# A change to a kernel

A Trainium2 kernel in raw Bass. Each change is traced through the code before it is run; then its result is given, and at the end why.

## The inputs

From the reference program:

~~~python
kernel_name = 'mk_xattn_ffn_d1_seqx_r8_6b2e9e'
~~~

The reference program's inputs, by name, type and shape:

~~~text
x: float32 [32, 128, 128]
ctx_1024: float32 [32, 128, 128]
L0_xattn_Wq: float32 [128, 128]
L0_xattn_bq: float32 [128]
L0_xattn_Wk: float32 [128, 128]
L0_xattn_bk: float32 [128]
L0_xattn_Wv: float32 [128, 128]
L0_xattn_bv: float32 [128]
L0_xattn_Wo: float32 [128, 128]
L0_xattn_bo: float32 [128]
L0_ffn_wqkv: float32 [2, 128, 1536]
L0_ffn_q_scale: float32 [2, 64]
L0_ffn_k_scale: float32 [2, 64]
L0_ffn_wo: float32 [2, 512, 128]
L0_ffn_ln_g: float32 [2, 128]
L0_ffn_ln_b: float32 [2, 128]
L0_ffn_w1: float32 [2, 128, 682]
L0_ffn_b1: float32 [2, 682]
L0_ffn_w2: float32 [2, 341, 128]
L0_ffn_b2: float32 [2, 128]
~~~

## The kernel

This version passes the check below. Parts that the changes do not touch are left out, as marked.

~~~python
from contextlib import ExitStack
import concourse.bass as bass
from concourse import mybir
fp32 = mybir.dt.float32
bf16 = mybir.dt.bfloat16
ALU = mybir.AluOpType
ACT = mybir.ActivationFunctionType
AX = mybir.AxisListType
LEAD = 4
class Signal:
    def __init__(self, sem, per):
        self.sem, self.per = sem, per
def after(signal, g, k=None):
    return (g + LEAD) * signal.per + (signal.per if k is None else k)
# ... lines 15 to 23 left out
def build(nc, ins, out):
    x, ctx_in = ins["x"], ins["ctx_1024"]
    NS, T, D = x.shape
    HX, DX = 16, 8
    HL, DL = 8, 64
    LAYERS = ins["L0_ffn_wqkv"].shape[0]
    INNER = HL * DL
    HID = ins["L0_ffn_w2"].shape[1]
    NJ = (HID + 127) // 128
    REST = HID - 128 * (NJ - 1)
    CH = 4
# ... lines 35 to 40 stand in the diff
    with ExitStack() as ctx:
        def sb(name, shape, dt=fp32):
            return ctx.enter_context(nc.sbuf_tensor(name, shape, dt))
        def signal(name, per=1):
            return Signal(ctx.enter_context(nc.semaphore(name)), per)
        x_all = sb("x_all", [128, NS, D])
        y_all = sb("y_all", [128, NS, D])
        ident = sb("ident", [128, 128])
        identb = sb("identb", [128, 128], bf16)
        shiftm = sb("shiftm", [128, 128])
        bandm = sb("bandm", [128, CH * 128], bf16)
        ropex = sb("ropex", [128, 2, DX])
# ... lines 53 to 59 stand in the diff
        biasx = sb("biasx", [128, 3 * D])
        box = sb("box", [128, D])
        wqkv = sb("wqkv", [128, 3 * INNER])
        wol = sb("wol", [128, INNER // 128, D])
        w1 = sb("w1", [128, 2 * HID])
        w2 = sb("w2", [128, NJ, D])
        b1 = sb("b1", [128, 2, NJ])
        lgb = sb("lgb", [128, 2])
        ctxb = sb("ctxb", [128, 2, D])
# ... lines 69 to 76 left out
        xn = sb("xn", [128, 2, D])
        hT = sb("hT", [128, 2, 2, 128])
        raw = sb("raw", [128, 2, 2, INNER])
        sq = sb("sq", [128, 2 * INNER])
        ss = sb("ss", [128, 2, 2 * HL])
        ssc = sb("ssc", [128, 2 * HL])
        rn = sb("rn", [128, 2, 2 * HL])
        t1 = sb("t1", [128, 2, 2, INNER])
# ... lines 85 to 95 stand in the diff
        oT = sb("oT", [128, INNER])
        yb = sb("yb", [128, 2, D])
        gate = sb("gate", [128, 2, NJ, 128])
        hid = sb("hid", [128, 2, NJ, 128])
        ps = ctx.enter_context(nc.psum_tensor("ps", [128, 8, 512], fp32))
        S = lambda n: ctx.enter_context(nc.semaphore(n))
        shift_zero, const_in, wx_loaded, setup_v, setup_t, setup_e = S("shift_zero"), S("const_in"), S("wx_loaded"), S("setup_v"), S("setup_t"), S("setup_e")
        x_in = [S("x_in0"), S("x_in1")]
        ctx_in_sem = [S("ctx_in0"), S("ctx_in1")]
        wl_in, wf_in, tab_ready, out_add, out_done = S("wl_in"), S("wf_in"), S("tab_ready"), S("out_add"), S("out_done")
        settled = S("settled")
        x_stat, x_mv, x_ve, x_rstd, x_norm = (signal(n) for n in ("x_stat", "x_mv", "x_ve", "x_rstd", "x_norm"))
# ... lines 108 to 116 stand in the diff
        l_yb, l_ht, l_htc = signal("l_yb"), signal("l_ht"), signal("l_htc", 2)
        l_qk, l_vp = signal("l_qk"), signal("l_vp")
        l_raw, l_sq, l_v, l_ss, l_ssc, l_rn = (signal(n) for n in ("l_raw", "l_sq", "l_v", "l_ss", "l_ssc", "l_rn"))
        l_t2, l_t1, l_add, l_rot = signal("l_t2", 2), signal("l_t1"), signal("l_add"), signal("l_rot")
        l_qkt, l_qktc = signal("l_qkt"), signal("l_qktc")
        l_s, l_max, l_sub, l_exp, l_pt, l_ptc, l_pv, l_rsum, l_o = (
            signal(n, HL // CH) for n in ("l_s", "l_max", "l_sub", "l_exp", "l_pt", "l_ptc", "l_pv", "l_rsum", "l_o"))
        l_ot, l_otc, l_wo = signal("l_ot"), signal("l_otc"), signal("l_wo")
        y_attn = signal("y_attn")
        f_yb, f_sh, f_stat, f_mv, f_ve, f_rstd = (signal(n) for n in ("f_yb", "f_sh", "f_stat", "f_mv", "f_ve", "f_rstd"))
        f_norm, f_t, f_tc, f_w1 = signal("f_norm", 2), signal("f_t"), signal("f_tc"), signal("f_w1", 2)
        f_gate, f_hid, f_w2 = signal("f_gate", NJ), signal("f_hid", NJ), signal("f_w2")
        def begin(eng, *signals):
            for s in signals:
                eng.sem_inc(s.sem, LEAD * s.per)
        def rows(j):
            return 128 if j < NJ - 1 else REST
        def bc(ap, shape):
            return ap.to_broadcast(shape)
        def settle(eng):
            eng.sem_inc(settled, 1)
# ... lines 138 to 147 stand in the diff
                eng.dma_start(wx_in[:, i, :], ins["L0_xattn_" + name]).then_inc(wx_loaded, 16)
            for dst, src in consts:
                eng.dma_start(dst, src).then_inc(const_in, 16)
            for i, name in enumerate(("bq", "bk", "bv")):
                eng.dma_start(biasx[:, i * D:(i + 1) * D],
                              ins["L0_xattn_" + name].partition_broadcast(128)).then_inc(const_in, 16)
            eng.dma_start(box[:, :], ins["L0_xattn_bo"].partition_broadcast(128)).then_inc(const_in, 16)
# ... lines 155 to 216 left out
                eng.dma_start(out[c * n:(c + 1) * n, :, :].rearrange("s t d -> t s d"),
                              x_all[:, c * n:(c + 1) * n, :]).then_inc(out_done, 16)
# ... lines 219 to 225 stand in the diff
            for i in range(4):
# ... lines 227 to 283 stand in the diff
                    mm.then_inc(x_pv.sem, 1)
                def o_T():
                    g = t - X_WEIGH
                    eng.wait_ge(x_o.sem, after(x_o, g))
                    eng.transpose(ps[:, 7, 256:384], o_sb[:, 0:128], ident[:, :]).then_inc(x_ot.sem, 1)
                def project_out():
                    g = t - X_WEIGH
                    eng.wait_ge(x_otc.sem, after(x_otc, g))
# ... lines 292 to 326 stand in the diff
            with eng.Fori(0, LAYERS) as layer:
                base = layer * NS
                def step_l(t, p, active):
                    def tokens_T():
                        g, b = base + t - L_PROJ, (p - L_PROJ) % 2
                        eng.wait_ge(l_yb.sem, after(l_yb, g))
                        eng.wait_ge(l_htc.sem, after(l_htc, g - 1))
                        eng.transpose(ps[:, 0, 0:128], yb[:, b, :], ident[:, :]).then_inc(l_ht.sem, 1)
                    def project_qk():
                        g, b = base + t - L_PROJ, (p - L_PROJ) % 2
                        eng.wait_ge(l_htc.sem, after(l_htc, g))
                        eng.wait_ge(l_sq.sem, after(l_sq, g - 1))
                        for c in range(2):
                            mm = eng.matmul(ps[:, 1 + c, :], hT[:, b, 0, :], wqkv[:, c * INNER:(c + 1) * INNER],
                                            start=True, stop=True)
                        mm.then_inc(l_qk.sem, 1)
# ... lines 343 to 348 left out
                    def qk_T():
                        g, b = base + t - L_SCORE, (p - L_SCORE) % 2
                        eng.wait_ge(l_rot.sem, after(l_rot, g))
                        eng.wait_ge(l_sub.sem, after(l_sub, g - 1))
                        for i in range(2 * INNER // 128):
                            mm = eng.transpose(ps[:, 4 + i // 4, (i % 4) * 128:(i % 4 + 1) * 128],
                                               rot[:, b, i * 128:(i + 1) * 128], ident[:, :])
                        mm.then_inc(l_qkt.sem, 1)
                    def scores():
# ... lines 358 to 361 left out
                        for h in range(HL):
# ... lines 363 to 365 left out
                            mm = eng.matmul(ps[:, 4 + c, s * 128:(s + 1) * 128], q, k,
# ... lines 367 to 369 left out
                    def prob_T(c):
                        g, b = base + t - L_WEIGH, (p - L_WEIGH) % 2
                        eng.wait_ge(l_exp.sem, after(l_exp, g, c + 1))
                        if c == 0:
                            eng.wait_ge(l_otc.sem, after(l_otc, g - 1))
                        else:
                            eng.wait_ge(y_attn.sem, after(y_attn, g - 1))
                        for h in range(c * CH, (c + 1) * CH):
                            mm = eng.transpose(ps[:, 6 + c, (h % CH) * 128:(h % CH + 1) * 128],
                                               prob[:, b, h, :], ident[:, :])
                        mm.then_inc(l_pt.sem, 1)
                    def weigh(c):
                        g, b = base + t - L_WEIGH, (p - L_WEIGH) % 2
                        eng.wait_ge(l_ptc.sem, after(l_ptc, g, c + 1))
                        if c == 0:
                            eng.wait_ge(l_v.sem, after(l_v, g))
                        for s in range(CH):
                            mm = eng.matmul(ps[:, 6 + c, s * (DL + 1):(s + 1) * (DL + 1)],
                                            probT[:, c * CH + s, :], vl[:, b, 2 * s + c, :], start=True, stop=True)
                        mm.then_inc(l_pv.sem, 1)
                    def o_T():
                        g = base + t - L_WEIGH
                        eng.wait_ge(l_o.sem, after(l_o, g))
                        for i in range(INNER // 128):
                            mm = eng.transpose(ps[:, 6, i * 128:(i + 1) * 128],
                                               o_sb[:, i * 128:(i + 1) * 128], ident[:, :])
                        mm.then_inc(l_ot.sem, 1)
                    def project_out():
# ... lines 398 to 400 left out
                        for i in range(NB):
                            mm = eng.matmul(ps[:, 7, 0:128], oT[:, i * 128:(i + 1) * 128], wol[:, i, :],
# ... lines 403 to 427 left out
                def step_f(t, p, active):
# ... lines 429 to 439 left out
                    def expand():
# ... lines 441 to 443 left out
                        for half, bank in ((1, 3 + 4 * b), (0, 2 + 4 * b)):
                            for j in range(NJ):
                                lo = half * HID + 128 * j
                                mm = eng.matmul(ps[0:rows(j), bank, j * 128:(j + 1) * 128],
                                                w1[:, lo:lo + rows(j)], hT[:, b, 0, :], start=True, stop=True)
                            mm.then_inc(f_w1.sem, 1)
                    def contract():
# ... lines 451 to 453 left out
                        for j in range(NJ):
                            k = rows(j) + (j == NJ - 1)
                            mm = eng.matmul(ps[:, 4, 0:128], hid[0:k, b, j, :], w2[0:k, j, :],
                                            start=(j == 0), stop=(j == NJ - 1))
                        mm.then_inc(f_w2.sem, 1)
# ... lines 459 to 465 left out
                        tokens_T()
                eng.wait_ge(wf_in, (layer + 1) * (16 * N_WF_IN))
# ... lines 468 to 474 stand in the diff
            def step_x(t, p, active):
                def tokens_T():
                    g, b = t - X_PROJ, (p - X_PROJ) % 2
# ... lines 478 to 528 stand in the diff
                def step_l(t, p, active):
                    def tokens_T():
# ... lines 531 to 533 left out
                        H = D // 2
                        eng.activation(hT[0:H, b, 0, :], ps[0:H, 0, 0:128], ACT.Copy).then_inc(l_htc.sem, 1)
                        eng.activation(hT[H:D, b, 0, 1:128], ps[H:D, 0, 0:127], ACT.Copy).then_inc(l_htc.sem, 1)
                    def prob_T(c):
                        g = base + t - L_WEIGH
                        eng.wait_ge(l_pt.sem, after(l_pt, g, c + 1))
                        eng.wait_ge(l_pv.sem, after(l_pv, g - 1, c + 1))
                        eng.activation(probT[:, c * CH:(c + 1) * CH, :].rearrange("p a b -> p (a b)"),
                                       ps[:, 6 + c, :], ACT.Copy).then_inc(l_ptc.sem, 1)
# ... lines 543 to 560 left out
                    def qk_T():
                        g, b = base + t - L_SCORE, (p - L_SCORE) % 2
                        eng.wait_ge(l_qkt.sem, after(l_qkt, g))
                        eng.wait_ge(l_s.sem, after(l_s, g - 2))
                        eng.activation(qkT[:, b, :], ps[:, 4:6, :].rearrange("p a b -> p (a b)"), ACT.Copy)\
                           .then_inc(l_qktc.sem, 1)
                    def exps(c):
                        g, b = base + t - L_SCORE, (p - L_SCORE) % 2
                        eng.wait_ge(l_sub.sem, after(l_sub, g, c + 1))
                        s = prob[:, b, c * CH:(c + 1) * CH, :].rearrange("p a b -> p (a b)")
                        eng.activation(s, s, ACT.Exp, scale=SCALE_L).then_inc(l_exp.sem, 1)
# ... lines 572 to 613 left out
                        tokens_T()
                eng.wait_ge(wf_in, (layer + 1) * (16 * N_WF_IN))
# ... lines 616 to 622 stand in the diff
            eng.memset(vx[:, :, :, :], 1.0).then_inc(setup_v, 1)
            eng.memset(vl[:, :, :, :], 1.0).then_inc(setup_v, 1)
            eng.memset(hid[:, :, :, :], 1.0).then_inc(setup_v, 1)
# ... lines 626 to 631 stand in the diff
            def step_x(t, p, active):
                def stats(k):
                    g, b = t - X_STAT, (p - X_STAT) % 2
                    if k == 0:
                        eng.wait_ge(x_in[b], 8 * (g - b + 2))
                        settle(eng)
                        eng.bn_stats(st[:, b, 0, :], x_all[:, bass.ds(t, 1), :]).then_inc(x_stat.sem, 1)
                    if k == 1:
                        eng.wait_ge(x_stat.sem, after(x_stat, g))
                        settle(eng)
                        eng.bn_aggr(mv[:, b, :], st[:, b, 0, :]).then_inc(x_mv.sem, 1)
                    if k == 2:
                        eng.wait_ge(x_mv.sem, after(x_mv, g))
                        eng.wait_ge(x_rstd.sem, after(x_rstd, g - 2))
                        eng.tensor_scalar(ve[:, b, :], mv[:, b, 1:2], EPS, None, ALU.add).then_inc(x_ve.sem, 1)
                def normalise():
                    g, b = t - X_PROJ, (p - X_PROJ) % 2
                    eng.wait_ge(x_rstd.sem, after(x_rstd, g))
                    eng.wait_ge(x_tr.sem, after(x_tr, g - 2))
                    eng.tensor_scalar(xn[:, b, :].unsqueeze(1), x_all[:, bass.ds(g, 1), :], mv[:, b, 0:1],
                                      rstd[:, b, :], ALU.subtract, ALU.mult).then_inc(x_norm.sem, 1)
                def bias_qk():
# ... lines 654 to 688 stand in the diff
                    o = ps[:, 7, 0:HX * (DX + 1)].rearrange("p (h d) -> p h d", d=DX + 1)
                    eng.reciprocal(rsum[:, :].unsqueeze(2), o[:, :, DX:DX + 1]).then_inc(x_rsum.sem, 1)
                def o_norm():
                    g = t - X_WEIGH
                    o = ps[:, 7, 0:HX * (DX + 1)].rearrange("p (h d) -> p h d", d=DX + 1)
                    eng.wait_ge(x_rsum.sem, after(x_rsum, g))
                    eng.wait_ge(x_ot.sem, after(x_ot, g - 1))
                    eng.tensor_tensor(o_sb[:, 0:128].rearrange("p (h d) -> p h d", d=DX), o[:, :, 0:DX],
                                      bc(rsum[:, :].unsqueeze(2), [128, HX, DX]), ALU.mult).then_inc(x_o.sem, 1)
# ... lines 698 to 717 left out
                def normalise_y():
                    g, b = t - X_Y, (p - X_Y) % 2
                    eng.wait_ge(x_rstd2.sem, after(x_rstd2, g))
                    eng.tensor_scalar(y_all[:, bass.ds(g, 1), :], x_all[:, bass.ds(g, 1), :],
                                      mv2[:, b, 0:1], rstd2[:, b, :], ALU.subtract, ALU.mult).then_inc(y_in.sem, 1)
                if active(X_PROJ):
# ... lines 724 to 727 left out
                    stats2(0)
                if active(X_STAT):
# ... lines 730 to 755 stand in the diff
                    bias_qk()
                if active(X_WEIGH):
                    o_norm()
                if active(X_ROT):
                    bias_v()
                if active(X_WEIGH):
                    residual()
            pipeline(eng, step_x, NS, X_Y)
            with eng.Fori(0, LAYERS) as layer:
# ... lines 765 to 771 left out
                def step_l(t, p, active):
# ... lines 773 to 802 left out
                    def maxima(c):
                        g, b = base + t - L_SCORE, (p - L_SCORE) % 2
                        eng.wait_ge(l_s.sem, after(l_s, g, c + 1))
                        eng.tensor_reduce(top[:, b, c * CH:(c + 1) * CH],
                                          ps[:, 4 + c, :].rearrange("p (h k) -> p h k", k=128), AX.X, ALU.max)\
                           .then_inc(l_max.sem, 1)
                    def subtract(c):
                        g, b = base + t - L_SCORE, (p - L_SCORE) % 2
                        eng.wait_ge(l_max.sem, after(l_max, g, c + 1))
                        eng.wait_ge(l_pt.sem, after(l_pt, g - 2, c + 1))
                        eng.tensor_tensor(prob[:, b, c * CH:(c + 1) * CH, :],
                                          ps[:, 4 + c, :].rearrange("p (h k) -> p h k", k=128),
                                          bc(top[:, b, c * CH:(c + 1) * CH].unsqueeze(2), [128, CH, 128]),
                                          ALU.subtract).then_inc(l_sub.sem, 1)
# ... lines 817 to 915 left out
            for c in range(4):
                part = x_all[:, c * n:(c + 1) * n, :]
# ... lines 918 to 924 stand in the diff
                def inv_std():
                    g, b = t - X_STAT, (p - X_STAT) % 2
                    eng.wait_ge(x_ve.sem, after(x_ve, g))
                    eng.wait_ge(x_norm.sem, after(x_norm, g - 2))
                    eng.tensor_tensor(rstd[:, b, :], ve[:, b, :], nhalf[:, 0:1], ALU.pow).then_inc(x_rstd.sem, 1)
                def rotary():
                    g, b = t - X_ROT, (p - X_ROT) % 2
                    eng.wait_ge(x_bias.sem, after(x_bias, g))
                    eng.wait_ge(x_rot.sem, after(x_rot, g - 2))
                    r = raw[:, 0, 0, 0:256].rearrange("p (h d) -> p h d", d=DX)
                    u = t1[:, b, 0, 0:256].rearrange("p (h d) -> p h d", d=DX)
                    w = t2[:, b, 0, 0:256].rearrange("p (h d) -> p h d", d=DX)
                    H2, NH = DX // 2, 2 * HX
                    eng.tensor_tensor(u, r, bc(ropex[:, 0:1, :], [128, NH, DX]), ALU.mult).then_inc(x_t.sem, 1)
                    eng.tensor_tensor(w[:, :, 0:H2], r[:, :, H2:DX], bc(ropex[:, 1:2, 0:H2], [128, NH, H2]),
# ... lines 940 to 951 stand in the diff
                    eng.wait_ge(x_norm.sem, after(x_norm, g))
                    eng.tensor_tensor(xi, xi, box[:, :].unsqueeze(1), ALU.add).then_inc(x_bo.sem, 1)
                def inv_std2():
                    g, b = t - X_Y, (p - X_Y) % 2
# ... lines 956 to 970 stand in the diff
                def step_l(t, p, active):
                    def copy_y():
# ... lines 973 to 975 left out
                        settle(eng)
                        eng.tensor_copy(yb[:, b:b + 1, :], y_all[:, bass.ds(t - L_PROJ, 1), :]).then_inc(l_yb.sem, 1)
                    def rotary():
                        g, b = base + t - L_ROT, (p - L_ROT) % 2
                        H2 = DL // 2
                        eng.wait_ge(l_raw.sem, after(l_raw, g))
                        eng.wait_ge(l_add.sem, after(l_add, g - 2))
                        r = raw[:, b, :, :].rearrange("p a (h d) -> p a h d", d=DL)
                        w = t2[:, b, :, :].rearrange("p a (h d) -> p a h d", d=DL)
                        for dst, src in ((slice(0, H2), slice(H2, DL)), (slice(H2, DL), slice(0, H2))):
                            eng.tensor_tensor(w[:, :, :, dst], r[:, :, :, src],
                                              bc(tab[:, 1:4:2, dst].unsqueeze(2), [128, 2, HL, H2]), ALU.mult)\
                               .then_inc(l_t2.sem, 1)
# ... lines 989 to 1023 left out
def constants(T, DX, HX, DL):
    import numpy as np
    f = np.float32
    ident = np.eye(128, dtype=f)
# ... lines 1028 to 1035 left out
    ropex = np.stack([np.cos(ang), np.sin(ang) * sign], axis=1)
    half = np.arange(0, DL, 2, dtype=f)
    inv = (f(1.0) / f(10000.0) ** (half / f(DL))).astype(f)
    ang = t[:, None] * inv[None, :]
    ang = np.concatenate([ang, ang], axis=-1).astype(f)
    base = (half + f(0.4 * DL)) / f(1.4 * DL)
    power = (t - f(T // 2)) / f(32.0)
    scale = (base[None, :] ** power[:, None]).astype(f)
    scale = np.concatenate([scale, scale], axis=-1)
# ... lines 1045 to 1053 stand in the diff
    from concourse.bass_utils import run_bass_kernel_spmd
    nc = bacc.Bacc("TRN2", target_bir_lowering=False, num_devices=1)
    arrays = {name: np.ascontiguousarray(inputs[name]) for name in _INS}
    arrays.update({k: np.ascontiguousarray(v) for k, v in constants(128, 8, 16, 64).items()})
    ins = {name: nc.dram_tensor(name + "_dram", a.shape, mybir.dt.from_np(a.dtype), kind="ExternalInput").ap()
           for name, a in arrays.items()}
    out = nc.dram_tensor("out_dram", inputs["x"].shape, fp32, kind="ExternalOutput").ap()
    build(nc, ins, out)
    r = run_bass_kernel_spmd(nc, [{name + "_dram": a for name, a in arrays.items()}], core_ids=[0])
    return r.results[0]["out_dram"]
~~~

## The check

Each version is built for the chip and then run in the instruction-level simulator with its race detector on. The run must end, and the outputs must be finite and agree with the reference within bounds. A version can fail by a data race, a semaphore race, a deadlock, NaN or inf, wrong values, a read of memory that it has not written, or a refusal by the build. The simulator fills memory that was never written with NaN and refuses most reads of bytes that still belong to an earlier tile. The race detector takes semaphore waits and drains, with what follows from them, as order. Queue order serves between TensorE's matmuls and transposes, except in the row-tile case below; on another engine it does not order a compute instruction's write after an earlier compute instruction's read, whatever the distance. It also counts as data races, when nothing orders them, two engines on one PSUM bank and 32-partition quadrant, reads included; two matmuls from different row tiles of one tiling mode into one bank and quadrant; and two Pool instructions in which different Q7 cores both read or both write the same 16 partitions, the cores being counted from each operand's start partition. A wait on an engine's compute instruction covers its earlier compute instructions. Most reads of SBUF or PSUM bytes last written under another tensor's name are refused, padding included.

## Change 1, to the kernel above

~~~diff
--- before.py
+++ after.py
@@ -35,6 +35,9 @@
     EPS = 1e-5
     SCALE_X = float(DX) ** -0.5
     SCALE_L = 8.0
+    NG, GW, SLOTS = HX // 2, 2 * DX, 6
+    KG = SLOTS * GW
+    HIGH, MID, LOW = (slice(0, 3), slice(2, 5)), (slice(3, 6, 2), slice(0, 6, 5)), (4, 1)
     X_STAT, X_PROJ, X_ROT, X_SCORE, X_WEIGH, X_Y = range(6)
     L_PROJ, L_ROT, L_SCORE, L_WEIGH = range(4)
     F_STAT, F_NORM, F_UP, F_DOWN = range(4)
@@ -53,7 +56,9 @@
         ropel = sb("ropel", [128, 4, DL])
         scales = sb("scales", [128, 4, DL])
         tab = sb("tab", [128, 4, DL])
-        hmask = sb("hmask", [128, HX])
+        gmask = sb("gmask", [128, 2])
+        selin = sb("selin", [3 * HX, HX])
+        sel = sb("sel", [3 * HX, HX, 128], bf16)
         nhalf = sb("nhalf", [128, 2 * HL])
         wx_in = sb("wx_in", [128, 4, D])
         wx = sb("wx", [128, 4, D])
@@ -85,11 +90,17 @@
         t2 = sb("t2", [128, 2, 2, INNER])
         rot = sb("rot", [128, 2, 2 * INNER])
         qkT = sb("qkT", [128, 2, 2 * INNER])
-        kx = sb("kx", [128, 2, HX, 128])
+        parts = sb("parts", [128, 2, 2, NG, SLOTS, GW], bf16)
+        rest = sb("rest", [128, 2 * D])
+        qx = sb("qx", [KG, 2, NG, 128], bf16)
+        kx = sb("kx", [KG, 2, NG, 2, 128], bf16)
+        topp = sb("topp", [128, 3, HX], bf16)
+        topr = sb("topr", [128, HX])
+        topT = sb("topT", [3 * HX, 128], bf16)
         vx = sb("vx", [128, 2, HX, DX + 1])
         vl = sb("vl", [128, 2, HL, DL + 1])
         top = sb("top", [128, 2, HX])
-        prob = sb("prob", [128, 2, HX, 128])
+        prob = sb("prob", [128, 2, HL, 128])
         probT = sb("probT", [128, HX, 128])
         rsum = sb("rsum", [128, HX])
         o_sb = sb("o_sb", [128, INNER])
@@ -108,9 +119,11 @@
         x_tr, x_trc, x_proj, x_vproj = (signal(n) for n in ("x_tr", "x_trc", "x_proj", "x_vproj"))
         x_bias, x_v = signal("x_bias"), signal("x_v")
         x_t, x_rot, x_bo = signal("x_t", 3), signal("x_rot"), signal("x_bo")
-        x_qkt, x_qc, x_kx = signal("x_qkt"), signal("x_qc"), signal("x_kx")
-        x_s, x_max, x_sub, x_exp = (signal(n, HX // CH) for n in ("x_s", "x_max", "x_sub", "x_exp"))
-        x_pt, x_ptc, x_pv = (signal(n, HX // CH) for n in ("x_pt", "x_ptc", "x_pv"))
+        x_hi, x_rest, x_mid, x_lo = signal("x_hi", 2), signal("x_rest"), signal("x_mid", 2), signal("x_lo", 2)
+        x_qkt, x_qkc = signal("x_qkt", 4), signal("x_qkc", 4)
+        x_s, x_max = signal("x_s", HX // CH), signal("x_max", HX // CH)
+        x_topp, x_topt, x_toptc = signal("x_topp", 4), signal("x_topt"), signal("x_toptc")
+        x_st, x_exp, x_pv = (signal(n, HX // CH) for n in ("x_st", "x_exp", "x_pv"))
         x_rsum, x_o, x_ot, x_otc, x_wo, x_res = (signal(n) for n in ("x_rsum", "x_o", "x_ot", "x_otc", "x_wo", "x_res"))
         x_stat2, x_mv2, x_ve2, x_rstd2 = (signal(n) for n in ("x_stat2", "x_mv2", "x_ve2", "x_rstd2"))
         y_in = signal("y_in")
@@ -138,10 +151,10 @@
         block = ctx.enter_context(nc.Block())
         consts = [(ident[:, :], ins["c_ident"]), (shiftm[:, :], ins["c_shift"]),
                   (sq[:, 0:128], ins["c_band"]), (ropex[:, :, :], ins["c_ropex"]), (ropel[:, :, :], ins["c_ropel"]),
-                  (hmask[:, :], ins["c_hmask"])]
+                  (gmask[:, :], ins["c_gmask"]), (selin[:, :], ins["c_sel"])]
         N_CONST = len(consts) + 4
         N_WL, N_WF_IN = 2 + 6, 4 + 2 * NJ + 2
-        N_SETUP = 7
+        N_SETUP = 8
         @block.sync
         def _(eng):
             for i, name in enumerate(("Wq", "Wk", "Wv", "Wo")):
@@ -219,7 +232,7 @@
             eng.wait_ge(out_done, 16 * OUT_CHUNKS)
         @block.tensor
         def _(eng):
-            begin(eng, x_tr, x_proj, x_vproj, x_qkt, x_s, x_pt, x_pv, x_ot, x_wo,
+            begin(eng, x_tr, x_proj, x_vproj, x_qkt, x_s, x_topt, x_st, x_pv, x_ot, x_wo,
                   l_ht, l_qk, l_vp, l_qkt, l_s, l_pt, l_pv, l_ot, l_wo, f_sh, f_t, f_w1, f_w2)
             eng.wait_ge(wx_loaded, 64)
             eng.wait_ge(const_in, 16 * N_CONST)
@@ -227,57 +240,66 @@
                 mm = eng.transpose(ps[:, 0, i * 128:(i + 1) * 128], wx_in[:, i, :], ident[:, :])
             mm.then_inc(setup_t, 1)
             eng.wait_ge(setup_e, 1)
+            eng.wait_ge(setup_v, N_SETUP)
             def step_x(t, p, active):
                 def project_in():
                     g, b = t - X_PROJ, (p - X_PROJ) % 2
                     eng.wait_ge(x_norm.sem, after(x_norm, g))
                     eng.wait_ge(ctx_in_sem[b], 8 * (g - b + 2))
                     eng.wait_ge(x_trc.sem, after(x_trc, g - 1))
-                    eng.transpose(ps[:, 0, 0:128], xn[:, b, :], ident[:, :])
-                    eng.transpose(ps[:, 0, 128:256], ctxb[:, b, :], ident[:, :]).then_inc(x_tr.sem, 1)
+                    eng.wait_ge(x_v.sem, after(x_v, g - 2))
+                    eng.wait_ge(x_bias.sem, after(x_bias, g - 1))
+                    eng.transpose(ps[:, 1, 0:128], xn[:, b, :], ident[:, :])
+                    eng.transpose(ps[:, 1, 128:256], ctxb[:, b, :], ident[:, :]).then_inc(x_tr.sem, 1)
                 def project_qk():
                     g, b = t - X_PROJ, (p - X_PROJ) % 2
                     eng.wait_ge(x_trc.sem, after(x_trc, g))
-                    eng.wait_ge(x_bias.sem, after(x_bias, g - 1))
-                    eng.wait_ge(x_v.sem, after(x_v, g - 2))
-                    eng.matmul(ps[:, 1, 0:128], hT[:, b, 0, :], wx[:, 0, :], start=True, stop=True)
-                    eng.matmul(ps[:, 1, 128:256], hT[:, b, 1, :], wx[:, 1, :], start=True, stop=True)\
+                    eng.matmul(ps[:, 1, 256:384], hT[:, b, 0, :], wx[:, 0, :], start=True, stop=True)
+                    eng.matmul(ps[:, 1, 384:512], hT[:, b, 1, :], wx[:, 1, :], start=True, stop=True)\
                        .then_inc(x_proj.sem, 1)
                 def project_v():
                     g, b = t - X_ROT, (p - X_ROT) % 2
-                    eng.wait_ge(x_v.sem, after(x_v, g - 1))
                     eng.wait_ge(x_bias.sem, after(x_bias, g))
-                    eng.matmul(ps[:, 1, 256:384], hT[:, b, 1, :], wx[:, 2, :], start=True, stop=True)\
+                    eng.matmul(ps[:, 1, 0:128], hT[:, b, 1, :], wx[:, 2, :], start=True, stop=True)\
                        .then_inc(x_vproj.sem, 1)
-                def qk_T():
-                    g, b = t - X_ROT, (p - X_ROT) % 2
-                    eng.wait_ge(x_rot.sem, after(x_rot, g))
-                    eng.wait_ge(x_qc.sem, after(x_qc, g - 1))
-                    eng.transpose(ps[:, 2, 0:128], rot[:, b, 0:128], ident[:, :])
-                    eng.transpose(ps[:, 2, 128:256], rot[:, b, 128:256], ident[:, :]).then_inc(x_qkt.sem, 1)
+                def parts_T(i):
+                    g, b = t - X_SCORE, (p - X_SCORE) % 2
+                    eng.wait_ge(x_lo.sem, after(x_lo, g))
+                    eng.wait_ge(x_qkc.sem, after(x_qkc, g - 1, i + 3))
+                    for n in range(4):
+                        mm = eng.matmul(ps[0:KG, 2 + i % 2, n * 128:(n + 1) * 128],
+                                        parts[:, b, i // 2, (i % 2) * 4 + n, :, :].rearrange("p s d -> p (s d)"),
+                                        identb[:, :], start=True, stop=True)
+                    mm.then_inc(x_qkt.sem, 1)
                 def scores(c):
                     g, b = t - X_SCORE, (p - X_SCORE) % 2
+                    eng.wait_ge(x_qkc.sem, after(x_qkc, g, 3 + c // 2))
+                    eng.wait_ge(x_max.sem, after(x_max, g - 1, c + 3))
+                    for n in range(2):
+                        mm = eng.matmul(ps[:, 4 + c % 2, n * 256:(n + 1) * 256], qx[:, b, 2 * c + n, :],
+                                        kx[:, b, 2 * c + n, :, :].rearrange("p a b -> p (a b)"), start=True, stop=True)
+                    mm.then_inc(x_s.sem, 1)
+                def maxima_T():
+                    g = t - X_WEIGH
+                    eng.wait_ge(x_topp.sem, after(x_topp, g))
+                    eng.wait_ge(x_res.sem, after(x_res, g - 1))
+                    eng.matmul(ps[0:3 * HX, 7, 256:384], topp[:, :, :].rearrange("p s h -> p (s h)"), identb[:, :],
+                               start=True, stop=True).then_inc(x_topt.sem, 1)
+                def scores_T(c):
+                    g, b = t - X_WEIGH, (p - X_WEIGH) % 2
                     if c == 0:
-                        eng.wait_ge(x_qc.sem, after(x_qc, g))
-                        eng.wait_ge(x_kx.sem, after(x_kx, g))
-                    eng.wait_ge(x_sub.sem, after(x_sub, g - 1, c + 3))
-                    eng.matmul(ps[:, 3 + c % 2, :], qkT[:, b, 0:128],
-                               kx[:, b, c * CH:(c + 1) * CH, :].rearrange("p a b -> p (a b)"),
-                               start=True, stop=True).then_inc(x_s.sem, 1)
-                def prob_T(c):
+                        eng.wait_ge(x_toptc.sem, after(x_toptc, g))
+                    eng.wait_ge(x_exp.sem, after(x_exp, g - 1, c + 3))
+                    for h in range(c * CH, (c + 1) * CH):
+                        dst = ps[:, 6 * (1 - c % 2), (h % CH) * 128:(h % CH + 1) * 128]
+                        eng.matmul(dst, sel[:, h, :], topT[:, :], start=True, stop=False)
+                        mm = eng.matmul(dst, kx[:, b, h // 2, h % 2, :], qx[:, b, h // 2, :], start=False, stop=True)
+                    mm.then_inc(x_st.sem, 1)
+                def weigh(c):
                     g, b = t - X_WEIGH, (p - X_WEIGH) % 2
                     eng.wait_ge(x_exp.sem, after(x_exp, g, c + 1))
-                    eng.wait_ge(x_ptc.sem, after(x_ptc, g - 1, c + 3))
-                    for h in range(CH):
-                        mm = eng.transpose(ps[:, 5 + c % 2, h * 128:(h + 1) * 128],
-                                           prob[:, b, c * CH + h, :], ident[:, :])
-                    mm.then_inc(x_pt.sem, 1)
-                def weigh(c):
-                    g, b = t - X_WEIGH, (p - X_WEIGH) % 2
-                    eng.wait_ge(x_ptc.sem, after(x_ptc, g, c + 1))
                     if c == 0:
                         eng.wait_ge(x_v.sem, after(x_v, g))
-                        eng.wait_ge(x_res.sem, after(x_res, g - 1))
                     for h in range(c * CH, (c + 1) * CH):
                         mm = eng.matmul(ps[:, 7, h * (DX + 1):(h + 1) * (DX + 1)], probT[:, h, :],
                                         vx[:, b, h, :], start=True, stop=True)
@@ -292,35 +314,42 @@
                     eng.matmul(ps[:, 7, 384:512], oT[:, 0:128], wx[:, 3, :], start=True, stop=True)\
                        .then_inc(x_wo.sem, 1)
                 if active(X_SCORE):
-                    scores(0)
-                if active(X_WEIGH):
-                    prob_T(0)
-                if active(X_SCORE):
-                    scores(1)
-                if active(X_WEIGH):
-                    prob_T(1)
+                    parts_T(0)
+                    parts_T(1)
                 if active(X_PROJ):
                     project_in()
                 if active(X_WEIGH):
+                    maxima_T()
+                if active(X_SCORE):
+                    parts_T(2)
+                if active(X_WEIGH):
+                    scores_T(0)
+                if active(X_SCORE):
+                    parts_T(3)
+                if active(X_WEIGH):
+                    scores_T(1)
                     weigh(0)
-                if active(X_ROT):
-                    qk_T()
+                if active(X_SCORE):
+                    scores(0)
+                if active(X_WEIGH):
+                    scores_T(2)
+                    weigh(1)
+                if active(X_SCORE):
+                    scores(1)
+                if active(X_WEIGH):
+                    scores_T(3)
+                    weigh(2)
                 if active(X_SCORE):
                     scores(2)
                 if active(X_WEIGH):
-                    prob_T(2)
-                    weigh(1)
+                    weigh(3)
                 if active(X_SCORE):
                     scores(3)
-                if active(X_WEIGH):
-                    prob_T(3)
-                    weigh(2)
+                if active(X_PROJ):
+                    project_qk()
                 if active(X_ROT):
                     project_v()
-                if active(X_PROJ):
-                    project_qk()
-                if active(X_WEIGH):
-                    weigh(3)
+                if active(X_WEIGH):
                     o_T()
                     project_out()
             pipeline(eng, step_x, NS, X_Y)
@@ -468,7 +497,7 @@
                 pipeline(eng, step_f, NS, F_DOWN)
         @block.scalar
         def _(eng):
-            begin(eng, x_trc, x_qc, x_exp, x_ptc, x_otc, l_htc, l_raw, l_sq, l_v, l_qktc, l_exp, l_ptc, l_otc,
+            begin(eng, x_trc, x_hi, x_qkc, x_toptc, x_exp, x_otc, l_htc, l_raw, l_sq, l_v, l_qktc, l_exp, l_ptc, l_otc,
                   f_tc, f_gate)
             eng.wait_ge(setup_t, 1)
             eng.activation(wx[:, :, :].rearrange("p a b -> p (a b)"), ps[:, 0, :], ACT.Copy).then_inc(setup_e, 1)
@@ -478,51 +507,65 @@
                     eng.wait_ge(x_tr.sem, after(x_tr, g))
                     eng.wait_ge(x_proj.sem, after(x_proj, g - 2))
                     eng.wait_ge(x_vproj.sem, after(x_vproj, g - 2))
-                    eng.activation(hT[:, b, :, :].rearrange("p a b -> p (a b)"), ps[:, 0, 0:256], ACT.Copy)\
+                    eng.activation(hT[:, b, :, :].rearrange("p a b -> p (a b)"), ps[:, 1, 0:256], ACT.Copy)\
                        .then_inc(x_trc.sem, 1)
-                def qk_T():
+                def high_parts(i):
                     g, b = t - X_ROT, (p - X_ROT) % 2
-                    eng.wait_ge(x_qkt.sem, after(x_qkt, g))
-                    eng.wait_ge(x_s.sem, after(x_s, g - 2))
-                    eng.wait_ge(x_kx.sem, after(x_kx, g - 2))
-                    eng.activation(qkT[:, b, 0:256], ps[:, 2, 0:256], ACT.Copy).then_inc(x_qc.sem, 1)
+                    eng.wait_ge(x_rot.sem, after(x_rot, g))
+                    eng.wait_ge(x_qkt.sem, after(x_qkt, g - 2))
+                    eng.activation(parts[:, b, i, :, HIGH[i], :],
+                                   bc(rot[:, b, i * D:(i + 1) * D].rearrange("p (g d) -> p g d", d=GW).unsqueeze(2),
+                                      [128, NG, 3, GW]), ACT.Copy).then_inc(x_hi.sem, 1)
+                def parts_T(i):
+                    g, b = t - X_SCORE, (p - X_SCORE) % 2
+                    eng.wait_ge(x_qkt.sem, after(x_qkt, g, i + 1))
+                    eng.wait_ge(x_st.sem, after(x_st, g - 2))
+                    n = 4 * (i % 2)
+                    src = ps[0:KG, 2 + i % 2, :].rearrange("p (g t) -> p g t", t=128)
+                    if i < 2:
+                        eng.activation(qx[:, b, n:n + 4, :], src, ACT.Copy).then_inc(x_qkc.sem, 1)
+                    else:
+                        eng.activation(kx[:, b, n:n + 4, 0, :], src, ACT.Copy, scale=gmask[0:KG, 0:1])
+                        eng.activation(kx[:, b, n:n + 4, 1, :], src, ACT.Copy, scale=gmask[0:KG, 1:2])\
+                           .then_inc(x_qkc.sem, 1)
+                def maxima_T():
+                    g = t - X_WEIGH
+                    eng.wait_ge(x_topt.sem, after(x_topt, g))
+                    eng.wait_ge(x_st.sem, after(x_st, g - 1))
+                    eng.activation(topT[:, :], ps[0:3 * HX, 7, 256:384], ACT.Copy).then_inc(x_toptc.sem, 1)
                 def exps(c):
-                    g, b = t - X_SCORE, (p - X_SCORE) % 2
-                    eng.wait_ge(x_sub.sem, after(x_sub, g, c + 1))
-                    s = prob[:, b, c * CH:(c + 1) * CH, :].rearrange("p a b -> p (a b)")
-                    eng.activation(s, s, ACT.Exp, scale=SCALE_X).then_inc(x_exp.sem, 1)
-                def prob_T(c):
                     g = t - X_WEIGH
-                    eng.wait_ge(x_pt.sem, after(x_pt, g, c + 1))
+                    eng.wait_ge(x_st.sem, after(x_st, g, c + 1))
                     eng.wait_ge(x_pv.sem, after(x_pv, g - 1, c + 1))
                     eng.activation(probT[:, c * CH:(c + 1) * CH, :].rearrange("p a b -> p (a b)"),
-                                   ps[:, 5 + c % 2, :], ACT.Copy).then_inc(x_ptc.sem, 1)
+                                   ps[:, 6 * (1 - c % 2), :], ACT.Exp, scale=SCALE_X).then_inc(x_exp.sem, 1)
                 def o_T():
                     g = t - X_WEIGH
                     eng.wait_ge(x_ot.sem, after(x_ot, g))
                     eng.wait_ge(x_wo.sem, after(x_wo, g - 1))
                     eng.activation(oT[:, 0:128], ps[:, 7, 256:384], ACT.Copy).then_inc(x_otc.sem, 1)
-                if active(X_WEIGH):
-                    prob_T(0)
-                    prob_T(1)
+                if active(X_SCORE):
+                    parts_T(0)
+                    parts_T(1)
+                if active(X_WEIGH):
+                    maxima_T()
                 if active(X_PROJ):
                     tokens_T()
+                if active(X_SCORE):
+                    parts_T(2)
+                if active(X_WEIGH):
+                    exps(0)
+                if active(X_SCORE):
+                    parts_T(3)
+                if active(X_WEIGH):
+                    exps(1)
                 if active(X_ROT):
-                    qk_T()
-                if active(X_SCORE):
-                    exps(0)
-                if active(X_WEIGH):
-                    prob_T(2)
-                if active(X_SCORE):
-                    exps(1)
-                if active(X_WEIGH):
-                    prob_T(3)
-                if active(X_SCORE):
+                    high_parts(0)
+                    high_parts(1)
+                if active(X_WEIGH):
                     exps(2)
-                if active(X_WEIGH):
+                    exps(3)
                     o_T()
-                if active(X_SCORE):
-                    exps(3)
             pipeline(eng, step_x, NS, X_Y)
             with eng.Fori(0, LAYERS) as layer:
                 base = layer * NS
@@ -616,7 +659,7 @@
                 pipeline(eng, step_f, NS, F_DOWN)
         @block.vector
         def _(eng):
-            begin(eng, x_stat, x_mv, x_ve, x_norm, x_bias, x_v, x_rot, x_max, x_sub, x_rsum, x_o, x_res,
+            begin(eng, x_stat, x_mv, x_ve, x_norm, x_bias, x_v, x_rot, x_rest, x_mid, x_lo, x_max, x_rsum, x_o, x_res,
                   x_stat2, x_mv2, x_ve2, y_in, l_ss, l_t1, l_add, l_rot, l_max, l_sub, l_rsum, l_o, y_attn,
                   f_stat, f_mv, f_ve, f_norm, f_hid)
             eng.memset(nhalf[:, :], -0.5).then_inc(setup_v, 1)
@@ -626,6 +669,7 @@
             eng.memset(rot[:, :, :], 0.0).then_inc(setup_v, 1)
             eng.wait_ge(const_in, 16 * N_CONST)
             eng.tensor_copy(identb[:, :], ident[:, :]).then_inc(setup_v, 1)
+            eng.tensor_copy(sel[:, :, :], bc(selin[:, :].unsqueeze(2), [3 * HX, HX, 128])).then_inc(setup_v, 1)
             eng.tensor_copy(bandm[:, :].rearrange("p (a b) -> p a b", a=CH),
                             bc(sq[:, 0:128].unsqueeze(1), [128, CH, 128])).then_inc(setup_v, 1)
             eng.wait_ge(setup_v, N_SETUP)
@@ -654,35 +698,48 @@
                     g = t - X_PROJ
                     eng.wait_ge(x_proj.sem, after(x_proj, g))
                     eng.wait_ge(x_t.sem, after(x_t, g - 1))
-                    eng.tensor_tensor(raw[:, 0, 0, 0:256], ps[:, 1, 0:256], biasx[:, 0:256], ALU.add)\
+                    eng.tensor_tensor(raw[:, 0, 0, 0:256], ps[:, 1, 256:512], biasx[:, 0:256], ALU.add)\
                        .then_inc(x_bias.sem, 1)
                 def bias_v():
                     g, b = t - X_ROT, (p - X_ROT) % 2
                     eng.wait_ge(x_vproj.sem, after(x_vproj, g))
                     eng.wait_ge(x_pv.sem, after(x_pv, g - 2))
-                    eng.tensor_tensor(vx[:, b, :, 0:DX], ps[:, 1, 256:384].rearrange("p (h d) -> p h d", d=DX),
+                    eng.tensor_tensor(vx[:, b, :, 0:DX], ps[:, 1, 0:128].rearrange("p (h d) -> p h d", d=DX),
                                       biasx[:, 256:384].rearrange("p (h d) -> p h d", d=DX), ALU.add)\
                        .then_inc(x_v.sem, 1)
                 def rotate():
                     g, b = t - X_ROT, (p - X_ROT) % 2
                     eng.wait_ge(x_t.sem, after(x_t, g))
-                    eng.wait_ge(x_qkt.sem, after(x_qkt, g - 2))
+                    eng.wait_ge(x_rest.sem, after(x_rest, g - 2))
                     eng.tensor_tensor(rot[:, b, 0:256], t1[:, b, 0, 0:256], t2[:, b, 0, 0:256], ALU.add)\
                        .then_inc(x_rot.sem, 1)
+                def remainder():
+                    g, b = t - X_ROT, (p - X_ROT) % 2
+                    eng.wait_ge(x_hi.sem, after(x_hi, g))
+                    eng.wait_ge(x_lo.sem, after(x_lo, g - 1))
+                    eng.tensor_tensor(rest[:, :].rearrange("p (a g d) -> p a g d", a=2, d=GW),
+                                      rot[:, b, 0:256].rearrange("p (a g d) -> p a g d", a=2, d=GW),
+                                      parts[:, b, :, :, 2, :], ALU.subtract).then_inc(x_rest.sem, 1)
+                def middle_parts(i):
+                    g, b = t - X_ROT, (p - X_ROT) % 2
+                    eng.wait_ge(x_rest.sem, after(x_rest, g))
+                    eng.tensor_copy(parts[:, b, i, :, MID[i], :],
+                                    bc(rest[:, i * D:(i + 1) * D].rearrange("p (g d) -> p g d", d=GW).unsqueeze(2),
+                                       [128, NG, 2, GW])).then_inc(x_mid.sem, 1)
+                def low_parts(i):
+                    g, b = t - X_ROT, (p - X_ROT) % 2
+                    eng.wait_ge(x_mid.sem, after(x_mid, g, i + 1))
+                    eng.tensor_tensor(parts[:, b, i, :, LOW[i], :],
+                                      rest[:, i * D:(i + 1) * D].rearrange("p (g d) -> p g d", d=GW),
+                                      parts[:, b, i, :, 5, :], ALU.subtract).then_inc(x_lo.sem, 1)
                 def maxima(c):
                     g, b = t - X_SCORE, (p - X_SCORE) % 2
                     eng.wait_ge(x_s.sem, after(x_s, g, c + 1))
+                    if c == 0:
+                        eng.wait_ge(x_topp.sem, after(x_topp, g - 2))
                     eng.tensor_reduce(top[:, b, c * CH:(c + 1) * CH],
-                                      ps[:, 3 + c % 2, :].rearrange("p (h k) -> p h k", k=128), AX.X, ALU.max)\
+                                      ps[:, 4 + c % 2, :].rearrange("p (h k) -> p h k", k=128), AX.X, ALU.max)\
                        .then_inc(x_max.sem, 1)
-                def subtract(c):
-                    g, b = t - X_SCORE, (p - X_SCORE) % 2
-                    eng.wait_ge(x_max.sem, after(x_max, g, c + 1))
-                    eng.wait_ge(x_pt.sem, after(x_pt, g - 2, c + 1))
-                    eng.tensor_tensor(prob[:, b, c * CH:(c + 1) * CH, :],
-                                      ps[:, 3 + c % 2, :].rearrange("p (h k) -> p h k", k=128),
-                                      bc(top[:, b, c * CH:(c + 1) * CH].unsqueeze(2), [128, CH, 128]),
-                                      ALU.subtract).then_inc(x_sub.sem, 1)
                 def inv_sums():
                     g = t - X_WEIGH
                     eng.wait_ge(x_pv.sem, after(x_pv, g))
@@ -730,26 +787,28 @@
                     stats(1)
                 if active(X_Y):
                     stats2(1)
-                if active(X_SCORE):
-                    maxima(0)
                 if active(X_STAT):
                     stats(2)
                 if active(X_Y):
                     stats2(2)
-                if active(X_SCORE):
-                    maxima(1)
-                    subtract(0)
                 if active(X_ROT):
                     rotate()
-                if active(X_SCORE):
-                    subtract(1)
-                    maxima(2)
                 if active(X_Y):
                     normalise_y()
                 if active(X_SCORE):
+                    maxima(0)
+                if active(X_ROT):
+                    remainder()
+                    middle_parts(0)
+                    middle_parts(1)
+                if active(X_SCORE):
+                    maxima(1)
+                if active(X_ROT):
+                    low_parts(0)
+                    low_parts(1)
+                if active(X_SCORE):
+                    maxima(2)
                     maxima(3)
-                    subtract(2)
-                    subtract(3)
                 if active(X_WEIGH):
                     inv_sums()
                 if active(X_PROJ):
@@ -918,7 +977,7 @@
                 eng.tensor_tensor(part, part, y_all[:, c * n:(c + 1) * n, :], ALU.add).then_inc(out_add, 1)
         @block.gpsimd
         def _(eng):
-            begin(eng, x_rstd, x_t, x_kx, x_bo, x_rstd2, l_yb, l_ssc, l_rn, l_t2, f_yb, f_rstd)
+            begin(eng, x_rstd, x_t, x_topp, x_bo, x_rstd2, l_yb, l_ssc, l_rn, l_t2, f_yb, f_rstd)
             eng.wait_ge(setup_v, N_SETUP)
             eng.wait_ge(const_in, 16 * N_CONST)
             def step_x(t, p, active):
@@ -940,12 +999,19 @@
                                       ALU.mult).then_inc(x_t.sem, 1)
                     eng.tensor_tensor(w[:, :, H2:DX], r[:, :, 0:H2], bc(ropex[:, 1:2, H2:DX], [128, NH, H2]),
                                       ALU.mult).then_inc(x_t.sem, 1)
-                def spread_k():
-                    g, b = t - X_ROT, (p - X_ROT) % 2
-                    eng.wait_ge(x_qc.sem, after(x_qc, g))
-                    eng.wait_ge(x_s.sem, after(x_s, g - 2))
-                    eng.tensor_tensor(kx[:, b, :, :], bc(qkT[:, b, 128:256].unsqueeze(1), [128, HX, 128]),
-                                      bc(hmask[:, :].unsqueeze(2), [128, HX, 128]), ALU.mult).then_inc(x_kx.sem, 1)
+                def split_maxima():
+                    g, b = t - X_WEIGH, (p - X_WEIGH) % 2
+                    eng.wait_ge(x_max.sem, after(x_max, g))
+                    eng.wait_ge(x_topt.sem, after(x_topt, g - 1))
+                    settle(eng)
+                    eng.tensor_copy(topp[:, 0, :], top[:, b, :]).then_inc(x_topp.sem, 1)
+                    eng.wait_ge(x_topp.sem, after(x_topp, g, 1))
+                    eng.tensor_tensor(topr[:, :], top[:, b, :], topp[:, 0, :], ALU.subtract).then_inc(x_topp.sem, 1)
+                    eng.wait_ge(x_topp.sem, after(x_topp, g, 2))
+                    settle(eng)
+                    eng.tensor_copy(topp[:, 1, :], topr[:, :]).then_inc(x_topp.sem, 1)
+                    eng.wait_ge(x_topp.sem, after(x_topp, g, 3))
+                    eng.tensor_tensor(topp[:, 2, :], topr[:, :], topp[:, 1, :], ALU.subtract).then_inc(x_topp.sem, 1)
                 def add_bo():
                     g = t - X_ROT
                     xi = x_all[:, bass.ds(g, 1), :]
@@ -956,15 +1022,15 @@
                     eng.wait_ge(x_ve2.sem, after(x_ve2, g))
                     eng.wait_ge(y_in.sem, after(y_in, g - 2))
                     eng.tensor_tensor(rstd2[:, b, :], ve2[:, b, :], nhalf[:, 0:1], ALU.pow).then_inc(x_rstd2.sem, 1)
-                if active(X_ROT):
-                    rotary()
-                    add_bo()
+                if active(X_WEIGH):
+                    split_maxima()
                 if active(X_STAT):
                     inv_std()
                 if active(X_Y):
                     inv_std2()
                 if active(X_ROT):
-                    spread_k()
+                    rotary()
+                    add_bo()
             pipeline(eng, step_x, NS, X_Y)
             with eng.Fori(0, LAYERS) as layer:
                 base = layer * NS
@@ -1045,9 +1111,10 @@
     sign = np.concatenate([-np.ones(DL // 2, f), np.ones(DL // 2, f)])
     cos, sin = np.cos(ang), np.sin(ang) * sign
     ropel = np.stack([cos * scale, sin * scale, cos / scale, sin / scale], axis=1)
-    hmask = (np.arange(128)[:, None] // DX == np.arange(HX)[None, :]).astype(f)
+    gmask = (np.arange(128)[:, None] // DX % 2 == np.arange(2)[None, :]).astype(f)
+    sel = -(np.arange(3 * HX)[:, None] % HX == np.arange(HX)[None, :]).astype(f)
     return {"c_ident": ident, "c_shift": shift, "c_band": band, "c_ropex": ropex.astype(f),
-            "c_ropel": ropel.astype(f), "c_hmask": hmask}
+            "c_ropel": ropel.astype(f), "c_gmask": gmask, "c_sel": sel}
 def kernel(**inputs):
     import numpy as np
     import concourse.bacc as bacc
~~~

### Trace

1. Hunks in order.
- Constants: NG=8, GW=16, SLOTS=6, KG=96, slot tables.
- SBUF: gmask, selin, sel, parts, rest, qx, kx, topp, topr, topT; prob shrinks to HL heads.
- Signals: x_hi, x_mid, x_lo (per 2), x_rest, x_topt, x_toptc (per 1), x_qkt, x_qkc, x_topp, x_st (per 4).
- Setup: one more constant DMA; N_SETUP 7→8.
- Tensor: begin list; project_in, project_qk and project_v all in bank 1; parts_T banks 2/3; scores 4/5; maxima_T bank 7; scores_T 6/0; new order.
- Scalar: high_parts, parts_T, maxima_T, exps from PSUM.
- Vector: begin list, sel copy, bank 1 columns, remainder, middle_parts, low_parts; subtract removed.
- Pool: split_maxima replaces spread_k; new order.
- Host: gmask, sel.

2. Leads. `after(s, g, k) = (g+4)*per + k` counts on `begin` adding `LEAD*per`. Tensor begins x_qkt, x_topt, x_st; scalar x_hi, x_qkc, x_toptc; vector x_rest, x_mid, x_lo; Pool x_topp. All new signals are covered. setup_v increments: nhalf, vx, vl, hid, rot, identb, sel, bandm = 8, equal to N_SETUP.

3. Slots. q: high in 0,1,2; mid in 3,5; low in 4. k: high in 2,3,4; mid in 0,5; low in 1. Products per slot: hi·mid, hi·lo, hi·hi, mid·hi, lo·hi, mid·mid. Slot 2 is high and slot 5 is mid on both sides, as `remainder` and `low_parts` read them. All six slots are written before `parts_T` waits for the full x_lo. Transposed row s*16+d has `row//8 % 2` equal to the head within the pair, which matches gmask. `scores(c)` gives groups 2c, 2c+1, that is heads 4c..4c+3 in column order. sel is -1 where row%16==h and topT rows are s*16+h, so the first matmul writes minus the maximum of each query column.

4. Accumulation in `scores_T`. The Trainium skill, PSUM page, says a first matmul clears the bits of the whole bank on its quadrants. Does a later head's `start=True` spoil an open group? Each head's pair closes before the next begins, and the output covers 128 partitions both times, so the second matmul adds onto set bits. In bank 7, `maxima_T` and `weigh` are single-matmul groups.

5. Bank 1. `project_in(g)` waits for x_trc(g-1), x_v(g-2), x_bias(g-1), the last scalar and vector readers. Scalar `tokens_T(g)` waits for x_tr(g) and so inherits these. `project_qk(g)` waits for x_trc(g). `project_v(g-1)` follows it in tensor order and waits only for x_bias(g-1). Vector `bias_qk(g)` reads `ps[:, 1, 256:512]` after `x_proj` and `x_t(g-1)`. `x_proj(g)` is raised by project_qk's second matmul, and `project_v(g-1)` is issued after that:
`eng.wait_ge(x_bias.sem, after(x_bias, g))` with its g = t-2, while bias_qk in the same step has g = t-1.

6. Numbers for step 5. Step t=2: X_PROJ has g=1, X_ROT has g=0. Tensor: `project_qk` (g=1) takes x_proj to 6. `project_v` (g=0) waits x_bias ≥ after(x_bias,0) = 5, met in step 1 by bias_qk(0), and writes `ps[:, 1, 0:128]` on all 128 partitions. Vector: `bias_qk` (g=1) waits x_proj ≥ 6 and x_t ≥ after(x_t,0) = 15, then reads `ps[:, 1, 256:512]` on all 128 partitions. Is bias_qk(1) ordered after project_v(0)? It has no x_vproj wait; `bias_v(0)` has one but comes later in the vector queue. x_t(0) comes from Pool `rotary(0)`, which waits for x_bias(0) and x_rot only. Earlier vector waits in step 2 (x_hi, x_mid, stats, rstd) reach back to scalar, vector, Pool or DMA work, none of it behind x_vproj(0): scalar waits x_vproj only at g-2. Is project_v(0) ordered after bias_qk(1)? That needs x_bias ≥ 6, and it waits for 5. Neither order exists.

7. The old order was `project_v()` then `project_qk()`. There the wait on x_proj(g) covered the earlier project_v(g-1), and project_qk carried its own bank waits. The swap removes that cover. The columns are disjoint, but the Trainium skill, PSUM page, states that a different address in the same bank and quadrant still collides, and the check counts two engines on one bank and quadrant as a data race. The pair repeats in a middle step: t=5 has bias_qk(4) waiting x_proj ≥ 9, project_v(3) waiting x_bias ≥ 8. There `inv_sums(1)` precedes bias_qk and waits for x_pv(1), raised by `weigh(3)`, which is issued before project_qk and so covers nothing later. In the last X_ROT step, t=NS+1, bias_qk is inactive and the pair is absent.

8. Anything earlier? Step 1: project_in(0) waits x_v ≥ 3, x_bias ≥ 4, x_trc ≥ 4, all met by the leads. tokens_T(0), project_qk(0), bias_qk(0) chain by x_tr, x_trc, x_proj. Step 2: project_in(1) needs x_bias(0), done in step 1. Vector `rotate(0)` needs Pool rotary(0), which needs x_bias(0). `remainder(0)` needs scalar `high_parts(0)`, behind tokens_T(1), which needs x_tr(1); x_norm(1) comes from `normalise`, whose place in the vector order is left out. No printed cycle stands before the pair of step 6.

9. Banks 2/3. `parts_T(i)` waits `after(x_qkc, g-1, i+3)`: for g=0 that is 15, 16, 17, 18. i=2 needs 17, the scalar copy of bank 2 for i=0; i=3 needs 18, bank 3. Scalar order parts_T(0), (1) supplies both. `scores(c)` waits counts 3,3,4,4, matching kx groups 0–3 and 4–7.

10. Banks 4/5 and 6/0. `after(x_max, g-1, c+3)`: c=2 needs maxima(0) of g, bank 4's reader. `after(x_exp, g-1, c+3)` does likewise for banks 6 and 0. Bank 0's setup copy is behind `setup_e`.

11. Bank 7. `maxima_T(g)` waits x_res(g-1), which follows x_wo and so x_otc(g-1). `weigh(0)` lost the x_res wait but follows maxima_T in tensor order and `scores_T(0)`'s wait on x_toptc(g). `o_T` waits x_o, after the vector reads.

12. SBUF reuse. parts[b]: high_parts waits x_qkt(g-2); vector writes follow through x_hi. rot[b]: x_rest(g-2) follows x_hi(g-2). rest: x_lo(g-1). qx/kx: x_st(g-2), later in tensor order than scores(g-2). top[b]: x_topp(g-2). topp: x_topt(g-1). topT: x_st(g-1). Pool steps in split_maxima wait on each other by x_topp, and touch SBUF only. Matmul operands in `parts_T`, `scores`, `maxima_T` and `scores_T` are bf16 pairs with fp32 PSUM outputs; whether the builder refuses any of these forms is not shown by the printed lines.

13. Weighing. Counts, slots and the other banks close. The fault found is the unordered tensor write `ps[:, 1, 0:128]` in project_v(g-1) against the vector read `ps[:, 1, 256:512]` in bias_qk(g), first at t=2, on every schedule, since no semaphore chain joins them. It is met before any output value matters. The forecast is a data race on PSUM bank 1.

Verdict before the run: it fails with a data race (chance of passing: 5 in 100).

### Result

The version failed with a data race.

~~~text
PsumBankConflict: PSUM bank conflict (core 0): DVE READ(ps) and the earlier PE WRITE(ps) both use PSUM bank 1, partitions 0-31, and nothing orders them: the earlier instruction is PE instruction #13 and engine DVE is only synchronized with PE instructions through #12.
Prior Instruction I-300 :  PE Matmult wait:S[x_bias]>=5 out=[dt.float32@ps_set+512:[[4096, 128], [1, 128]]] in=[dt.float32@wx_set+256:[[512, 128], [1, 128]], dt.float32@hT_set+128:[[512, 128], [1, 128]]] start_tensor_calc=True stop_tensor_calc=True tile_size=(128, 128) tile_position=(0, 0)  update:S[x_vproj]++1
Current Instruction I-2998 : DVE TensorTensor wait:S[x_t]>=15 out=[dt.float32@raw_set:[[2048, 128], [1, 256]]] in=[dt.float32@ps_set+768:[[4096, 128], [1, 256]], dt.float32@biasx_set:[[384, 128], [1, 256]]] op=AluOpType.add  update:S[x_bias]++1
~~~

## Trying a fix

Steps 5 to 7 found this fault: PE instruction #13, waiting `x_bias` >= 5, is `project_v(0)`, and the DVE read waiting `x_t` >= 15 is `bias_qk(1)`, covered only through #12, `project_qk(1)`. `bias_qk(g)` must also wait for `x_vproj` of g-1. Swapping the calls would uncover `tokens_T`'s read.

~~~diff
--- before.py
+++ after.py
@@ -698,4 +698,5 @@
                     g = t - X_PROJ
                     eng.wait_ge(x_proj.sem, after(x_proj, g))
+                    eng.wait_ge(x_vproj.sem, after(x_vproj, g - 1))
                     eng.wait_ge(x_t.sem, after(x_t, g - 1))
                     eng.tensor_tensor(raw[:, 0, 0, 0:256], ps[:, 1, 256:512], biasx[:, 0:256], ALU.add)\
~~~

`bias_qk(1)` now waits for `x_vproj` >= 5, raised by `project_v(0)`; for g=0 the lead of 4 meets it. No cycle arises: `project_v(g-1)` needs only `x_bias(g-1)` of the step before, and stands ahead of `o_T`. In step NS+1, `scores(2)` waits for `maxima(0)`, which covers the earlier `bias_v`. The remaining risk is a second fault that the first hid, in later steps or left-out lines; the other printed banks appear to close. Chance of passing: 84 in 100.

The patched version passed the check.

The run confirms that the added `x_vproj` wait in `bias_qk` orders its read after `project_v(g-1)`; the patched version was not run on a chip. The patch cures the fault and keeps the new tensor order. It gives up the overlap of `bias_qk(g)` with `project_v(g-1)`, which the bank does not allow. The printed lines show no other place to mend.

## Why change 1 failed

The rule is the check's: two engines on one PSUM bank and quadrant need an order, whatever the columns. Before the change `project_v()` came first in the tensor queue, so the `x_proj` wait covered it. A chip could be harmed: the Trainium skill, "PSUM — Partial Sum Buffer", states that a TensorE write and a VectorE read on disjoint columns of one bank and quadrant raise `PSUM_COLLISION` when they overlap, and the read can return wrong data (not run here).

The trace in hindsight. Steps 5 to 7 decided it, and they hold against the runs. Step 8 rested on left-out lines for the place of `normalise` in the vector order; the first run reached the pair, so no earlier deadlock or race stood there. Step 12's doubt about the builder is settled: the version built. The patched version differs only in one wait of `bias_qk`, and its pass agrees with steps 2 to 4 and 9 to 12 in the simulator.

To carry over. When TensorE stages that write one PSUM bank are reordered, check each ScalarE or VectorE access to that bank and quadrant against each TensorE write to them: a wait, or a chain of waits, must put one after the other. A wait on a TensorE compute instruction covers the compute instructions issued before it, but none issued after it. Disjoint columns give no protection.
